# A change to a kernel

A Trainium2 kernel in raw Bass. Each change is traced through the code before it is run; then its result is given, and at the end why.

## The inputs

The reference program's inputs, by name, type and shape:

~~~text
L0_attn_x: float32 [8, 1024, 256]
L0_attn_A: float32 [256, 16, 16]
L0_attn_Bm: float32 [256, 16]
L0_attn_Cm: float32 [256, 16]
L0_attn_Dm: float32 [256]
L0_attn_ln_w: float32 [256]
L0_attn_ln_b: float32 [256]
L0_attn_W_out: float32 [256, 256]
L0_attn_b_out: float32 [256]
L0_ffn_router_weight: float32 [8, 256]
L0_ffn_correction_bias: float32 [8]
L0_ffn_w_gate: float32 [8, 256, 128]
L0_ffn_w_up: float32 [8, 256, 128]
L0_ffn_w_down: float32 [8, 128, 256]
L0_ffn_sw_gate: float32 [256, 128]
L0_ffn_sw_up: float32 [256, 128]
L0_ffn_sw_down: float32 [128, 256]
L1_attn_w_qkv: float32 [768, 256]
L1_attn_w_o: float32 [256, 256]
L1_ffn_wg: float32 [256, 8]
L1_ffn_w1: float32 [8, 256, 1024]
L1_ffn_b1: float32 [8, 1024]
L1_ffn_w2: float32 [8, 1024, 256]
L1_ffn_b2: float32 [8, 256]
~~~

## The kernel

This version passes the check below. Parts that the changes do not touch are left out, as marked.

~~~python
import concourse.bass as bass
from concourse import mybir
from contextlib import ExitStack
class Steps:
    def __init__(self, eng, sem):
        self.eng, self.sem, self.n, self.trip, self.per, self.base, self.first = eng, sem, 0, None, 0, 0, 0
    def mark(self, ins):
        ins.then_inc(self.sem, 1)
        self.n += 1
    def value(self):
        return self.n if self.trip is None else self.trip * self.per + (self.n - self.first * self.per)
    def settle(self):
        self.eng.wait_ge(self.sem, self.value())
    def run(self, ins):
        self.mark(ins)
        self.settle()
# ... lines 17 to 24 left out
):
    f32, f32r, bf16 = mybir.dt.float32, mybir.dt.float32r, mybir.dt.bfloat16
    u32, i32 = mybir.dt.uint32, mybir.dt.int32
    ALU, ACT, AX = mybir.AluOpType, mybir.ActivationFunctionType, mybir.AxisListType
    ds = bass.ds
    P = 128
    NB, S, D = x_in.shape
    TB = S // P
    NT = NB * TB
    N = NB * S
    ST = A_in.shape[1]
    CG = P // ST
    NG = D // CG
    DK = D // P
    E, _, I = wg_in.shape
# ... lines 40 to 42 left out
    ROW = D + 2
    Q0 = 2 * NT + E
# ... lines 45 to 60 left out
    ctx = ExitStack()
    with ctx:
        def sb(name, shape, dt=f32, c=ctx):
            return c.enter_context(nc.sbuf_tensor(name, shape, dt))
# ... lines 65 to 67 left out
        def sem(name):
            if name not in sems:
                sems[name] = ctx.enter_context(nc.semaphore(name))
            return sems[name]
        ident = sb("ident", [P, P])
        flip = sb("flip", [P, P])
        tri = sb("tri", [P, P], bf16)
        ones_b = sb("ones_b", [P, P], bf16)
        mask8 = sb("mask8", [P, CG])
        warm = sb("warm", [P, 1])
        half_neg = sb("half_neg", [P, TB])
        zeros = sb("zeros", [P, 2 * ROW])
        part = sb("part", [P, 1])
# ... lines 81 to 83 left out
        rw = sb("rw", [P, DK, E])
# ... lines 85 to 87 left out
        tile_e = sb("tile_e", [1, Q0], i32)
        ef = sb("ef", [P, Q0])
        vq = sb("vq", [P, Q0])
        tq = sb("tq", [P, Q0])
        mv = sb("mv", [P, 2, TB, 2])
# ... lines 93 to 110 stand in the diff
        dcg = sb("dcg", [CG, NG], f32, cB)
        gt = sb("gt", [P, NG, NB, TB], f32, cB)
        cB.close()
        cK = ExitStack()
        kev = sb("kev", [CG, NG, P], f32, cK)
        cK.close()
        cG = ExitStack()
        gs = sb("gs", [NT, D * ST], f32, cG)
        cG.close()
# ... lines 120 to 128 left out
        idxu = sb("idxu", [P, 4, 1], u32)
        cX = ExitStack()
        xn = sb("xn", [P, NT, ROW], f32, cX)
        sgu = sb("sgu", [P, DK, 2 * I], f32, cX)
# ... lines 133 to 150 stand in the diff
        nvq = sb("nvq", [P, Q0], f32, cQ)
        i64 = sb("i64", [P, NT], f32, cQ)
        se = [sb(f"se{i}", [P, E], f32, cQ) for i in range(6)]
        cQ.close()
        th = sb("th", [P, TR, CG, P], f32, cS)
        vst = sb("vst", [P, 2, P], f32, cS)
        hb = sb("hb", [P, 2, CG, NT], f32, cS)
        cS.close()
# ... lines 159 to 161 left out
        cM = ExitStack()
# ... lines 163 to 170 left out
        cM.close()
        cE = ExitStack()
# ... lines 173 to 204 left out
        cE.close()
        cE1.close()
        cX.close()
        cF = ExitStack()
# ... lines 209 to 222 left out
        cF.close()
        cO = ExitStack()
        ol = sb("ol", [P, 2, 4, 2, D], f32, cO)
        oo = sb("oo", [P, 2, 4, D], f32, cO)
        cO.close()
# ... lines 228 to 237 stand in the diff
                    sp.dma_start(rw[:, k, :], rw_in[:, k * P:(k + 1) * P].rearrange("e p -> p e")).then_inc(sem("rw_in"), 16)
                for j, v in enumerate((lnw_in, lnb_in)):
                    sp.dma_start(cols[:, 2 * j:2 * j + 2], v.rearrange("(k p) -> p k", p=P)).then_inc(sem("cols_in"), 16)
                with sp.Fori(0, NB // 2) as t:
# ... lines 242 to 251 stand in the diff
                    sp.dma_start(sgu[:, :, k * I:(k + 1) * I], wd.rearrange("(k p) i -> p k i", p=P)).then_inc(sem("shared_in"), 16)
                sp.dma_start(sdn[:, :], swd_in).then_inc(sem("shared_in"), 16)
                sp.dma_start(bo[:, :], bout_in.partition_broadcast(P)).then_inc(sem("shared_in"), 16)
                sp.wait_ge(sem("zeros"), 1)
                with sp.Fori(0, Q0 // 2) as j:
                    sp.dma_start(disp_fill[:, ds(2 * j, 2), :], zeros[:, :].rearrange("p (a c) -> p a c", a=2)).then_inc(sem("filled0"), 16)
                sp.dma_start(kpad.rearrange("(a p) c -> p a c", p=P), zeros[:, 0:4 * P].rearrange("p (a c) -> p a c", a=2)).then_inc(sem("kpad_zero"), 16)
                sp.wait_ge(sem("kpad_zero"), 16)
# ... lines 260 to 265 stand in the diff
                with sp.Fori(1, NG // TR) as t:
                    for r in range(TR):
                        sp.wait_ge(sem("y_ps"), t * TR + (r - TR + 1))
                        sp.dma_start(th[:, r, :, :], toep[ds(t * TR + r, 1)].rearrange("o s l i -> s (o l) i")).then_inc(sem(f"th_in{r}"), 16)
                sp.wait_ge(sem("y_ps"), NG)
                for j, w in enumerate((Wout_in, wqkv_in[2 * D:3 * D, :], wo_in)):
# ... lines 272 to 277 left out
                with sp.Fori(1, Q0 // 8) as t:
# ... lines 279 to 284 left out
                def end_load(t, r):
                    if not isinstance(t, int) or r:
# ... lines 287 to 291 left out
                with sp.Fori(1, NB) as t:
# ... lines 293 to 297 left out
                def rows(n, r, first):
# ... lines 299 to 304 left out
                with sp.Fori(1, NBLK // 2) as n:
                    for r in range(2):
                        rows(n * 2 + r, r, False)
# ... lines 308 to 312 left out
                with sp.Fori(1, NB) as t:
# ... lines 314 to 317 left out
        def _(pool):
            for j, (ap, v) in enumerate(((ident, 0.0), (flip, 0.0), (tri, 1.0), (ones_b, 1.0), (mask8, 1.0), (half_neg, -0.5), (zeros, 0.0))):
# ... lines 320 to 325 left out
            nc.gpsimd.affine_select(out=ident[:, :], in_=ident[:, :], compare_op=ALU.not_equal, fill=1.0, base=0,
# ... lines 327 to 329 left out
            nc.gpsimd.affine_select(out=tri[:, :], in_=tri[:, :], compare_op=ALU.is_gt, fill=0.0, base=0,
                                    pattern=[[1, P]], channel_multiplier=-1).then_inc(sem("consts"), 1)
            nc.gpsimd.affine_select(out=mask8[:, :], in_=mask8[:, :], compare_op=ALU.is_ge, fill=0.0, base=0,
                                    pattern=[[-ST, CG]], channel_multiplier=1).then_inc(sem("consts"), 1)
            pool.wait_ge(sem("consts"), 4)
            nc.gpsimd.affine_select(out=mask8[:, :], in_=mask8[:, :], compare_op=ALU.is_gt, fill=0.0, base=ST,
                                    pattern=[[ST, CG]], channel_multiplier=-1).then_inc(sem("consts"), 1)
            io = dict(allow_small_or_imprecise_dtypes=True)
            nc.gpsimd.iota(part[:, :], [[0, 1]], base=0, channel_multiplier=1, **io).then_inc(sem("consts"), 1)
# ... lines 339 to 348 stand in the diff
            nc.gpsimd.iota(i64[:, :], [[P, NT]], base=0, channel_multiplier=0, **io).then_inc(sem("iotas"), 1)
            pool.wait_ge(sem("routed0"), 1)
            pool.wait_ge(sem("xn_done"), NB)
            pool.wait_ge(sem("filled0"), 16 * (Q0 // 2))
            for i in range(NT):
                for k in range(2):
                    nc.gpsimd.indirect_dma_start(disp, bass.IndirectOffsetOnAxis(ap=slot_u[:, i, k:k + 1], axis=0),
                                                 xn[:, i, :], None).then_inc(sem("dispatched0"), 16)
            pool.wait_ge(sem("dispatched0"), 16 * 2 * NT)
            pool.sem_inc(sem("scattered0"), 1)
            with pool.Fori(0, Q0 // 8) as t:
# ... lines 360 to 365 left out
            for r in range(2):
                pool.wait_ge(sem(f"e_out{r}"), 64 * (Q0 // 8))
# ... lines 368 to 374 left out
            def pows(k, n):
                pool.wait_ge(sem(("z_var", "x1_var")[k]), n + 1)
                nc.gpsimd.tensor_tensor(erstd[:, k, :], evar[:, k, :], half_neg[:, 0:4], ALU.pow).then_inc(sem(("z_rstd", "x1_rstd")[k]), 1)
            def put1(b, half):
                pool.wait_ge(sem("slot1"), b + 1)
                for i in range(b * TB + half * 4, b * TB + half * 4 + 4):
                    nc.gpsimd.indirect_dma_start(disp, bass.IndirectOffsetOnAxis(ap=slot1[:, i, 0:1], axis=0),
                                                 xn[:, i, :], None).then_inc(sem("dispatched1"), 16)
            pows(0, 0)
            for n in range(2 * NB):
                pool.wait_ge(sem("xg_in"), 16 * (n + 1))
                nc.gpsimd.tensor_tensor(xg[:, :, :], xg[:, :, :], xn[:, 4 * n:4 * n + 4, 0:D], ALU.add).then_inc(sem("xg_sum"), 1)
                pool.wait_ge(sem("xg_sum"), 2 * n + 1)
                nc.gpsimd.tensor_tensor(xg[:, :, :], xg[:, :, :], bo[:, :].unsqueeze(1).broadcast_to([P, 4, D]), ALU.add).then_inc(sem("xg_sum"), 1)
# ... lines 389 to 396 left out
            for i in range(NT):
                nc.gpsimd.indirect_dma_start(disp, bass.IndirectOffsetOnAxis(ap=slot1[:, i, 1:2], axis=0),
                                             xn[:, i, :], None).then_inc(sem("dispatched1"), 16)
# ... lines 400 to 440 left out
            with pool.Fori(0, E // 2 - 1) as t:
                for r in range(2):
                    expert(t * 2 + r, r)
            expert(E - 2, 0)
            expert(E - 1, 1, True)
            pool.wait_ge(sem("f_out"), 64 * NBLK)
# ... lines 447 to 490 stand in the diff
            def out_pair(t):
                for r in range(2):
# ... lines 493 to 499 stand in the diff
                    nc.scalar.activation(yb[:, :, ds(t * 2 * CG + r * CG, CG)], view(6 + r, "p (l i) -> p i l", l=CG), ACT.Copy).then_inc(sem("y_done"), 1)
            out_pair(0)
            with act.Fori(1, NG // 2) as t:
                out_pair(t)
            nc.scalar.activation(warm[:, :], part[:, :], ACT.Silu).then_inc(sem("warm"), 1)
            def expert0(q, r, parts=(0, 1, 2)):
                if 0 in parts:
                    act.wait_ge(sem("eT_ps"), q + 1)
                    if not isinstance(q, int) or q >= 2:
                        act.wait_ge(sem("eg_ps"), q - 1)
                    nc.scalar.activation(eT[:, r, :, :], bank[r][:, 0:DK * P].rearrange("p (k m) -> p k m", k=DK), ACT.Copy).then_inc(sem("eT"), 1)
                if 1 in parts and (not isinstance(q, int) or q >= 1):
                    act.wait_ge(sem("eg_ps"), q)
                    if not isinstance(q, int) or q >= 3:
                        act.wait_ge(sem("eh"), q - 2)
                    nc.scalar.activation(esg[:, 1 - r, :], bank[3 - r][:, 0:I], ACT.Silu).then_inc(sem("esg"), 1)
                if 2 in parts and (not isinstance(q, int) or q >= 2):
                    act.wait_ge(sem("ehT_ps"), q - 1)
                    if not isinstance(q, int) or q >= 4:
                        act.wait_ge(sem("ey_ps"), q - 3)
                    nc.scalar.activation(ehT[:, r, :], bank[4 + r][:, 0:P], ACT.Copy).then_inc(sem("ehT"), 1)
            for q in range(8):
                expert0(q, q % 2)
            with act.Fori(1, Q0 // 8) as t:
                for a in range(8):
                    expert0(t * 8 + a, a % 2)
            expert0(Q0, Q0 % 2, (1, 2))
            expert0(Q0 + 1, (Q0 + 1) % 2, (2,))
            def end_copy(n):
                if not isinstance(n, int) or n >= 1:
                    act.wait_ge(sem("xT_ps"), n)
                    act.wait_ge(sem("xs4"), n)
                act.sem_inc(sem("act_passed"), 1)
                nc.scalar.activation(xs4[:, :, :], xn[:, ds(n * 4, 4), 0:D], ACT.Copy).then_inc(sem("xs4"), 1)
            def end_xT(n):
# ... lines 535 to 537 left out
                for k in range(DK):
                    nc.scalar.activation(xT4[:, k, :], bank[k][:, :], ACT.Copy).then_inc(sem("xT4"), 1)
            def end_gelu(n):
# ... lines 541 to 543 left out
                for k in range(DK):
                    nc.scalar.activation(gT4[:, k, :], bank[k][:, :], ACT.Gelu, bias=cols[:, 2 + k:3 + k],
                                         scale=cols[:, k:k + 1]).then_inc(sem("gT4"), 1)
# ... lines 547 to 551 left out
            def end_rows(n):
                act.wait_ge(sem("n4"), n + 1)
                act.sem_inc(sem("act_passed"), 1)
                nc.scalar.activation(xn[:, ds(n * 4, 4), 0:D], n4[:, :, :], ACT.Copy).then_inc(sem("xn1"), 1)
            def end_nT(n, b, r):
                for j in range(2):
# ... lines 558 to 561 left out
                    act.sem_inc(sem("act_passed"), 1)
# ... lines 563 to 578 left out
            act.wait_ge(sem("ey_ps"), Q0)
# ... lines 580 to 592 left out
            nc.scalar.activation(warm[:, :], part[:, :], ACT.Relu).then_inc(sem("warm"), 1)
            def high(n):
                act.wait_ge(sem("fT_ps"), n + 1)
                act.wait_ge(sem("h_ps"), n * HK)
                for k in range(DK):
                    nc.scalar.activation(fTh[:, k, :], bank[k][:, :], ACT.Copy).then_inc(sem("fTh"), 1)
            def hidden(e, n, j):
# ... lines 600 to 602 left out
                act.sem_inc(sem("act_passed"), 1)
                nc.scalar.activation(hf[:, j % 2, :], bank[2 + j % 2][:, :], ACT.Relu, bias=b1c[:, ds(e, 1), j]).then_inc(sem("hf"), 1)
            act.wait_ge(sem("fT_ps"), 1)
            for k in range(DK):
                nc.scalar.activation(fTh[:, k, :], bank[k][:, :], ACT.Copy).then_inc(sem("fTh"), 1)
# ... lines 608 to 613 left out
            with act.Fori(0, E - 1) as e:
# ... lines 615 to 619 left out
            nc.scalar.activation(gates1[:, :, 0], rdiff[:, :], ACT.Sigmoid, scale=-1.0).then_inc(sem("gates1"), 1)
            nc.scalar.activation(gates1[:, :, 1], rdiff[:, :], ACT.Sigmoid).then_inc(sem("gates1"), 1)
# ... lines 622 to 624 left out
            with act.Fori(0, NB) as t:
# ... lines 626 to 628 left out
                act.wait_ge(sem(f"stored{r}"), 16 * NB)
        @block.tensor
        def _(pe):
# ... lines 632 to 737 stand in the diff
                last = nc.tensor.matmul(bank[o // 512][0:NT, o % 512:o % 512 + ST], xn[:, :, d],
                                        pt[:, d // CG, (d % CG) * ST:(d % CG + 1) * ST], start=True, stop=True)
            last.then_inc(sem("g_ps"), 1)
            pe.wait_ge(sem("gs"), D * ST // 512)
            for g in range(NG):
                last = nc.tensor.transpose(bank[g // 8][:, (g % 8) * NT:(g % 8 + 1) * NT], gs[:, g * P:(g + 1) * P], ident[0:NT, 0:NT])
            last.then_inc(sem("gt_ps"), 1)
            with pe.Fori(0, TB - 1) as c:
                pe.wait_ge(sem("states"), c + 1)
                for g in range(NG):
                    last = nc.tensor.matmul(bank[5][:, g * NB:(g + 1) * NB], blk(bd1, g),
                                            hs[:, g, :, ds(c, 1)].rearrange("p b o -> p (b o)"), start=True, stop=True)
                last.then_inc(sem("step_ps"), 1)
            def out_pair(u, h2):
                t = u * 2 + h2
                for r in range(2):
                    pe.wait_ge(sem("vst"), t * 2 + (r + 1))
                    pe.wait_ge(sem("hb"), t * 2 + (r + 1))
                    if not isinstance(t, int) or t:
                        pe.wait_ge(sem("y_done"), t * 2 + (r - 1))
                    nc.tensor.matmul(bank[6 + r][:, :], vst[:, r, :], hb[:, r, :, :].rearrange("p l i -> p (l i)"),
                                     start=True, stop=False, skip_group_check=True)
                    pe.wait_ge(sem(f"th_in{2 * h2 + r}"), u * 16 + 16)
                    for l in range(CG):
                        last = nc.tensor.matmul(bank[6 + r][:, l * NT:(l + 1) * NT], th[:, 2 * h2 + r, l, :],
                                                xn[:, :, ds(t * 2 * CG + (r * CG + l), 1)].rearrange("p i o -> p (i o)"),
                                                start=False, stop=(l == CG - 1), skip_group_check=True)
# ... lines 765 to 767 left out
            with pe.Fori(1, NG // TR) as u:
# ... lines 769 to 801 left out
            def back0(q, r):
# ... lines 803 to 805 left out
                nc.tensor.transpose(bank[4 + r][:, 0:P], eh[:, r, :], ident[:, :]).then_inc(sem("ehT_ps"), 1)
# ... lines 807 to 834 left out
            def end_turn(n, src, turned, ready, free, freed, done):
                pe.wait_ge(sem(ready), n + 1)
# ... lines 837 to 841 left out
                last.then_inc(sem(done), 1)
# ... lines 843 to 878 left out
            def end_ranks(b):
# ... lines 880 to 883 left out
                nc.tensor.matmul(bank[7][:, P + w:P + 2 * w], ones_b[:, :], mm, start=True, stop=True).then_inc(sem("rk_ps"), 1)
# ... lines 885 to 898 left out
            pe.wait_ge(sem("ey"), Q0)
# ... lines 900 to 942 left out
            def down2(e, n, r, par):
                pe.wait_ge(sem("w_split"), e * 4 + 4)
                pe.wait_ge(sem("fy_free"), n + 1)
                for j in range(HK):
                    pe.wait_ge(sem("h_lo"), n * HK + (j + 3))
                    for a in range(4):
                        o = bank[4 + 2 * par + a // 2][:, (a % 2) * D:(a % 2 + 1) * D]
                        hh, hl = hTh[:, j, a * P:(a + 1) * P], hTl[:, j, a * P:(a + 1) * P]
                        for i, (x, y) in enumerate(((hh, w2h), (hh, w2l), (hl, w2h))):
# ... lines 952 to 962 left out
            with pe.Fori(0, E // 2 - 1) as t:
# ... lines 964 to 970 left out
        def _(dve):
            v = nc.vector
            for r in range(2):
# ... lines 974 to 979 stand in the diff
                    st.mark(v.bn_stats(bst[:, r, j, :], xl[:, r, j, :]))
                st.settle()
                dve.sem_inc(sem("dve_passed"), 1)
                for j in range(TB):
                    st.mark(v.bn_aggr(mv[:, r, j, :], bst[:, r, j, :]))
                st.settle()
                st.run(v.tensor_scalar(vare[:, r, :], mv[:, r, :, 1], EPS, None, ALU.add))
                dve.sem_inc(sem("ln0_var"), 1)
                dve.wait_ge(sem("ln0_rstd"), t * 2 + (r + 1))
                if not isinstance(t, int):
                    dve.wait_ge(sem("tp_ready"), t * TB + (r - 1) * (TB // 2))
                    dve.wait_ge(sem("xn_done"), t * 2 + (r - 1))
                for j in range(TB):
                    st.mark(v.tensor_scalar(nst[:, r, j, :], xl[:, r, j, :], mv[:, r, j, 0:1], rstd[:, r, j:j + 1],
                                            ALU.subtract, ALU.mult))
                st.settle()
                dve.sem_inc(sem("ln0_rows"), 1)
                dve.sem_inc(sem(f"x_free{r}"), 1)
            for r in range(2):
                ln_batch(0, r)
            with dve.Fori(1, NB // 2) as t:
                st.enter(t, 2 * (3 * TB + 1), 1)
                for r in range(2):
                    ln_batch(t, r)
            st.leave(NB // 2 - 1)
            c = st
            sg, sc, t2, t3, t4, t5, t6 = rt
            G2 = E // 2
            H2 = G2 // 2
            def bce(ap):
                return ap.unsqueeze(1).broadcast_to([P, NT, E])
# ... lines 1011 to 1018 left out
            dve.wait_ge(sem("sig0"), 1)
# ... lines 1020 to 1043 left out
            dve.sem_inc(sem("chosen0"), 1)
# ... lines 1045 to 1052 left out
            dve.wait_ge(sem("ranks0"), 1)
# ... lines 1054 to 1060 left out
            c.run(v.tensor_tensor_scan(out=flat(run), data0=flat(one), data1=flat(tot), initial=0.0, op0=ALU.mult, op1=ALU.add))
# ... lines 1062 to 1065 left out
            c.run(v.tensor_tensor(flat(tot).rearrange(et, e=E), cnt[:, :].unsqueeze(2).broadcast_to([P, E, NT]),
                                  i64[:, :].unsqueeze(1).broadcast_to([P, E, NT]), ALU.is_gt))
            c.run(v.tensor_reduce(tiles[:, :], flat(tot).rearrange(et, e=E), AX.X, ALU.add))
            c.run(v.memset(tmp8[:, :], 1.0))
            c.run(v.tensor_tensor_scan(out=ends[:, :], data0=tmp8[:, :], data1=tiles[:, :], initial=0.0, op0=ALU.mult, op1=ALU.add))
            c.run(v.tensor_tensor(starts[:, :], ends[:, :], tiles[:, :], ALU.subtract))
            c.run(v.tensor_scalar(base8[:, :], starts[:, :], float(P), None, ALU.mult))
            c.run(v.tensor_tensor(t6[:, :, :], view(0, "p (t e) -> p t e", e=E), flat(run).rearrange("p (e t) -> p t e", e=E), ALU.add))
            c.run(v.tensor_tensor(t6[:, :, :], t6[:, :, :], bce(base8[:, :]), ALU.add))
            for k, oh in enumerate((oh0, oh1)):
                c.run(v.tensor_tensor(oh[:, :, :], oh[:, :, :], t6[:, :, :], ALU.mult))
                c.run(v.tensor_reduce(r1[5][:, :, k], oh[:, :, :], AX.X, ALU.add))
            c.run(v.tensor_copy(slot_u[:, :, :], r1[5][:, :, :]))
            dve.sem_inc(sem("routed0"), 1)
            qe = [P, Q0, E]
            c.run(v.tensor_tensor(q8[:, :, :], iq[:, :].unsqueeze(2).broadcast_to(qe), ends[:, :].unsqueeze(1).broadcast_to(qe), ALU.is_ge))
            c.run(v.tensor_reduce(ef[:, :], q8[:, :, :], AX.X, ALU.add))
# ... lines 1083 to 1085 left out
            c.run(v.tensor_tensor(q8[:, :, :], ef[:, :].unsqueeze(2).broadcast_to(qe), iota8[:, :].unsqueeze(1).broadcast_to(qe), ALU.is_equal))
            c.run(v.tensor_tensor(q8[:, :, :], q8[:, :, :], tmp8[:, :].unsqueeze(1).broadcast_to(qe), ALU.mult))
            c.run(v.tensor_reduce(nvq[:, :], q8[:, :, :], AX.X, ALU.add))
            c.run(v.tensor_tensor(nvq[:, :], nvq[:, :], iq128[:, :], ALU.subtract))
# ... lines 1090 to 1137 stand in the diff
            for j in range(4):
                w.mark(v.tensor_copy(gt[:, 8 * j:8 * j + 8, :, :].rearrange("p g b t -> p (g b t)"), bank[j][:, :]))
            w.settle()
            with dve.Fori(0, TB - 1) as t:
                dve.wait_ge(sem("step_ps"), t + 1)
                v.tensor_tensor(hs[:, :, :, ds(t + 1, 1)].rearrange("p g b o -> p (g b) o"), bank[5][:, 0:NG * NB].unsqueeze(2),
                                gt[:, :, :, ds(t, 1)].rearrange("p g b o -> p (g b) o"), ALU.add).then_inc(sem("states"), 1)
            dve.wait_ge(sem("states"), TB)
            def spread(t):
                for r in range(2):
                    if not isinstance(t, int):
                        dve.wait_ge(sem("y_ps"), t * 2 + (r - 1))
                    sh = [P, CG, NT]
                    v.tensor_tensor(hb[:, r, :, :], hs[:, ds(t * 2 + r, 1), :, :].rearrange("p o b t -> p o (b t)").broadcast_to(sh),
                                    mask8[:, :].unsqueeze(2).broadcast_to(sh), ALU.mult).then_inc(sem("hb"), 1)
            spread(0)
            with dve.Fori(1, NG // 2) as t:
                spread(t)
            for j, w in enumerate((woT, wvT, waT)):
                dve.wait_ge(sem("wT_ps"), j + 1)
                v.tensor_copy(w[:, :, :].rearrange("p k d -> p (k d)"), bank[j][:, :]).then_inc(sem("wT"), 1)
            z = st
            def numbers(u, r, t):
# ... lines 1161 to 1163 left out
                z.run(v.tensor_tensor(idx[:, :], idx[:, :], vq[:, ds(u * 4, 4)], ALU.mult))
                z.run(v.tensor_tensor(eidx[:, r, :, 0], idx[:, :], tq[:, ds(u * 4, 4)], ALU.add))
                dve.sem_inc(sem("e_idxu"), 1)
            def expert0(q, a, t, parts=(0, 1)):
                loop = not isinstance(q, int)
                r = a % 2
                if 0 in parts:
# ... lines 1171 to 1173 left out
                    v.tensor_tensor(eh[:, r, :], bank[2 + r][:, I:2 * I], esg[:, r, :], ALU.mult).then_inc(sem("eh"), 1)
# ... lines 1175 to 1217 left out
            def end_hidden(n):
# ... lines 1219 to 1221 left out
                v.tensor_tensor(hT4[:, :], sl4[:, :], bank[3][:, :], ALU.mult).then_inc(sem("hT4"), 1)
# ... lines 1223 to 1254 left out
            v0, v1, key0, key1, ps0, va = (x[:, :] for x in k1[0:6])
# ... lines 1256 to 1309 left out
            dve.wait_ge(sem("ey"), Q0)
# ... lines 1311 to 1346 left out
            for b in range(NB):
                dve.wait_ge(sem("att_ps"), b + 1)
                rows_ = yb[:, b * TB:(b + 1) * TB, :]
                v.tensor_tensor(rows_, rows_, bank[5 + b % 2][:, 0:D].unsqueeze(1).broadcast_to([P, TB, D]), ALU.add).then_inc(sem("att_add"), 1)
# ... lines 1351 to 1446 left out
~~~

## The check

Each version is built for the chip and then run in the instruction-level simulator with its race detector on. The run must end, and the outputs must be finite and agree with the reference within bounds. A version can fail by a data race, a semaphore race, a deadlock, NaN or inf, wrong values, a read of memory that it has not written, or a refusal by the build. The simulator fills memory that was never written with NaN and refuses most reads of bytes that still belong to an earlier tile. The race detector takes semaphore waits and drains, with what follows from them, as order. Queue order serves between TensorE's matmuls and transposes, except in the row-tile case below; on another engine it does not order a compute instruction's write after an earlier compute instruction's read, whatever the distance. It also counts as data races, when nothing orders them, two engines on one PSUM bank and 32-partition quadrant, reads included; two matmuls from different row tiles of one tiling mode into one bank and quadrant; and two Pool instructions in which different Q7 cores both read or both write the same 16 partitions, the cores being counted from each operand's start partition. A wait on an engine's compute instruction covers its earlier compute instructions. Most reads of SBUF or PSUM bytes last written under another tensor's name are refused, padding included.

## Change 1, to the kernel above

~~~diff
--- before.py
+++ after.py
@@ -93,18 +93,11 @@
         bst = sb("bst", [P, 2, TB, 6])
         vare = sb("vare", [P, 2, TB])
         rstd = sb("rstd", [P, 2, TB])
-        cR = ExitStack()
-        xl = sb("xl", [P, 2, TB, D], f32, cR)
-        nst = sb("nst", [P, 2, TB, D], f32, cR)
-        xt = sb("xt", [P, 2, 2, DK, P], f32, cR)
-        cR.close()
         cB = ExitStack()
         bd0 = sb("bd0", [P, NG, CG, ST], f32, cB)
         bd1 = sb("bd1", [P, NG, CG, ST], f32, cB)
-        ur = sb("ur", [P, NG, P], f32, cB)
+        ur = sb("ur", [P, NG, P + ST], f32, cB)
         pt = ur
-        c0 = sb("c0", [P, NG, ST], f32, cB)
-        c1 = sb("c1", [P, NG, ST], f32, cB)
         bcg = sb("bcg", [2 * NG, P], f32, cB)
         bc = sb("bc", [P, 2 * NG], f32, cB)
         bbd = sb("bbd", [P, NG, CG], f32, cB)
@@ -133,18 +126,25 @@
         sdn = sb("sdn", [P, D], f32, cX)
         bo = sb("bo", [P, D], f32, cX)
         cW = ExitStack()
+        xl = sb("xl", [P, 2, TB, D], f32, cW)
+        cW.close()
+        cW = ExitStack()
         wgu = sb("wgu", [P, E * DK, 2 * I], f32, cW)
         cW.close()
         cE1 = ExitStack()
         yl = sb("yl", [P, 2, 4, 2, D], f32, cE1)
         cS = ExitStack()
-        vv = sb("vv", [P, NG, P], f32, cS)
+        vv = sb("vv", [P, NG, P + ST], f32, cS)
         hs = sb("hs", [P, NG, NB, TB], f32, cS)
+        cR = ExitStack()
+        nst = sb("nst", [P, 2, TB, D], f32, cR)
+        xt = sb("xt", [P, 2, 2, DK, P], f32, cR)
+        cR.close()
         cQ = ExitStack()
         rt = [sb(f"rt{i}", [P, NT, E], f32, cQ) for i in range(7)]
         mb = sb("mb", [P, NT, E], bf16, cQ)
         r1 = [sb(f"r1_{i}", [P, NT, 2], f32, cQ) for i in range(6)]
-        q8 = sb("q8", [P, Q0, E], f32, cQ)
+        q8 = gt[:, :, :, :].rearrange("p g b t -> p (g b t)")[:, 0:Q0 * E].rearrange("p (q e) -> p q e", e=E)
         iq = sb("iq", [P, Q0], f32, cQ)
         iq128 = sb("iq128", [P, Q0], f32, cQ)
         trq = sb("trq", [P, Q0], f32, cQ)
@@ -228,10 +228,31 @@
         bank = [pb(f"bank{i}", [P, 512]) for i in range(8)]
         def view(i, pat, **k):
             return bank[i][:, :].rearrange(pat, **k)
+        LV = 7
+        chunks = []
+        for lv in range(LV):
+            gr = NG // 2
+            while gr * ((1 << lv) + ST) > 512:
+                gr //= 2
+            chunks += [(lv, g, gr) for g in range(0, NG, gr)]
+        def level(lv):
+            return [(n, g, gr) for n, (l, g, gr) in enumerate(chunks) if l == lv]
+        def spread_done(n):
+            return sum(2 + CG + (2 if lv < LV - 1 else 0) for lv, _, _ in chunks[0:n + 1])
+        def before(n):
+            lv, g, gr = chunks[n]
+            own = [i for i, g0, gr0 in level(lv - 1) if g0 < g + gr] if lv else []
+            return max(own + [n - 2])
+        plan = [("batch", 0), ("batch", 1)]
+        for b in range(2, NB - 1):
+            plan += [("level", b - 2), ("batch", b)]
+        plan += [("batch", NB - 1), ("level", LV - 2), ("level", LV - 1)]
         block = ctx.enter_context(nc.Block())
         disp_fill = disp[0:TRASH, :].rearrange("(a p) c -> p a c", p=P)
         @block.sync
         def _(sp):
+            sp.dma_start(bcg[0:NG, :], Bm_in.rearrange("(g l) n -> g (l n)", l=CG)).then_inc(sem("state_in"), 16)
+            sp.dma_start(bcg[NG:2 * NG, :], Cm_in.rearrange("(g l) n -> g (l n)", l=CG)).then_inc(sem("state_in"), 16)
             sp.dma_start(cb[:, :], cb_in.partition_broadcast(P)).then_inc(sem("cb_in"), 16)
             with nc.allow_non_contiguous_dma(reason="small"):
                 for k in range(DK):
@@ -242,10 +263,9 @@
                     for r in range(2):
                         sp.wait_ge(sem(f"x_free{r}"), t + 1)
                         sp.dma_start(xl[:, r, :, :], x_v[ds(2 * t + r, 1)].rearrange("o p t d -> p (o t) d")).then_inc(sem(f"x_in{r}"), 16)
-                sp.dma_start(bcg[0:NG, :], Bm_in.rearrange("(g l) n -> g (l n)", l=CG)).then_inc(sem("state_in"), 16)
-                sp.dma_start(bcg[NG:2 * NG, :], Cm_in.rearrange("(g l) n -> g (l n)", l=CG)).then_inc(sem("state_in"), 16)
-                sp.dma_start(dcg[:, :], Dm_in.rearrange("(g l) -> l g", l=CG)).then_inc(sem("state_in"), 16)
-                sp.dma_start(c0[:, :, :], A_in.rearrange("(g l) n m -> (l n) g m", l=CG)).then_inc(sem("state_in"), 16)
+                sp.dma_start(dcg[:, :], Dm_in.rearrange("(g l) -> l g", l=CG)).then_inc(sem("dcg_in"), 16)
+                for r in range(2):
+                    sp.wait_ge(sem(f"x_free{r}"), NB // 2 + 1)
                 for k, wd in ((0, wg_in), (1, wu_in)):
                     sp.dma_start(wgu[:, :, k * I:(k + 1) * I], wd.rearrange("e (k p) i -> p (e k) i", p=P)).then_inc(sem("wgu_in"), 16)
                 for k, wd in ((0, swg_in), (1, swu_in)):
@@ -260,6 +280,7 @@
                 sp.wait_ge(sem("kernels"), 1)
                 sp.dma_start(kpad[:, 0:P].rearrange("(g l) j -> l g j", l=CG), kev[:, :, :]).then_inc(sem("kpad_in"), 16)
                 sp.wait_ge(sem("kpad_in"), 16)
+                sp.wait_ge(sem("routed0"), 2)
                 toep = bass.AP(kpad.tensor, 0, [[CG * 2 * P, NG], [1, P], [2 * P, CG], [1, P]])
                 for r in range(TR):
                     sp.dma_start(th[:, r, :, :], toep[r]).then_inc(sem(f"th_in{r}"), 16)
@@ -339,10 +360,21 @@
             nc.gpsimd.iota(iota8[:, :], [[1, E]], base=0, channel_multiplier=0, **io).then_inc(sem("consts"), 1)
             nc.gpsimd.iota(w8[:, :], [[-1, E]], base=E, channel_multiplier=0, **io).then_inc(sem("consts"), 1)
             nc.gpsimd.iota(xn[:, :, D:D + 1], [[2 * P, NT], [0, 1]], base=0, channel_multiplier=2, **io).then_inc(sem("consts"), 1)
-            with pool.Fori(0, NB // 2) as t:
-                for r in range(2):
-                    pool.wait_ge(sem("ln0_var"), t * 2 + (r + 1))
-                    nc.gpsimd.tensor_tensor(rstd[:, r, :], vare[:, r, :], half_neg[:, :], ALU.pow).then_inc(sem("ln0_rstd"), 1)
+            for what, i in plan:
+                if what == "batch":
+                    pool.wait_ge(sem("ln0_var"), i + 1)
+                    nc.gpsimd.tensor_tensor(rstd[:, i % 2, :], vare[:, i % 2, :], half_neg[:, :], ALU.pow).then_inc(sem("ln0_rstd"), 1)
+                elif i < LV - 1:
+                    for n, g, gr in level(i):
+                        pool.wait_ge(sem("spread"), spread_done(n - 1) + 2)
+                        pool.wait_ge(sem("v_ps"), n + 1)
+                        full = [P, gr, CG, ST]
+                        nc.gpsimd.tensor_tensor(bd0[:, g:g + gr, :, :], ur[:, g:g + gr, P:].unsqueeze(2).broadcast_to(full),
+                                                mask8[:, :].unsqueeze(1).unsqueeze(3).broadcast_to(full), ALU.mult).then_inc(sem("bd0"), 1)
+            pool.wait_ge(sem("k_out"), NG // 4)
+            pool.wait_ge(sem("dcg_in"), 16)
+            nc.gpsimd.tensor_tensor(kev[:, :, P - 1], kev[:, :, P - 1], dcg[:, :], ALU.add).then_inc(sem("kernels"), 1)
+            pool.wait_ge(sem("logits0"), 1)
             nc.gpsimd.iota(iq[:, :], [[1, Q0]], base=0, channel_multiplier=0, **io).then_inc(sem("iotas"), 1)
             nc.gpsimd.iota(iq128[:, :], [[P, Q0]], base=0, channel_multiplier=0, **io).then_inc(sem("iotas"), 1)
             nc.gpsimd.iota(trq[:, :], [[P, Q0]], base=2 * N, channel_multiplier=1, **io).then_inc(sem("iotas"), 1)
@@ -447,44 +479,50 @@
             pool.sem_inc(sem("f_stored"), 1)
         @block.scalar
         def _(act):
+            with nc.allow_non_contiguous_dma(reason="rows of a state matrix"):
+                act.dma_start(ur[:, :, P:], A_in.rearrange("(g l) n m -> (l n) g m", l=CG)).then_inc(sem("state_in"), 16)
             act.wait_ge(sem("consts"), 9)
-            nc.scalar.activation(warm[:, :], part[:, :], ACT.Sigmoid).then_inc(sem("warm"), 1)
-            def ln_batch(t, r):
-                act.wait_ge(sem("ln0_rows"), t * 2 + (r + 1))
-                act.sem_inc(sem("act_passed"), 1)
-                nc.scalar.activation(xn[:, ds(t * 2 * TB + r * TB, TB), 0:D], nst[:, r, :, :], ACT.Copy).then_inc(sem("xn_done"), 1)
+            for c in range(NG // 4):
+                act.wait_ge(sem("at_ps"), c + 1)
+                nc.scalar.activation(bd1[:, 4 * c:4 * c + 4, :, :].rearrange("p g l m -> p (g l m)"), bank[3 + c % 2][:, :], ACT.Copy).then_inc(sem("at_bd"), 1)
+            act.wait_ge(sem("v0"), 1)
+            nc.scalar.activation(vv[:, :, P - 1:P], bank[7][:, 2 * NG:3 * NG].unsqueeze(2), ACT.Copy).then_inc(sem("v_first"), 1)
+            def ln_batch(b):
+                act.wait_ge(sem("ln0_rows"), b + 1)
+                nc.scalar.activation(xn[:, b * TB:(b + 1) * TB, 0:D], nst[:, b % 2, :, :], ACT.Copy).then_inc(sem("xn_done"), 1)
                 for h in range(TB // 2):
-                    act.wait_ge(sem("tp_ready"), t * TB + (r * TB // 2 + h + 1))
-                    if not isinstance(t, int) or r or h >= 2:
-                        act.wait_ge(sem("xt_used"), t * TB + (r * TB // 2 + h - 1))
+                    n = b * TB // 2 + h
+                    act.wait_ge(sem("tp_ready"), n + 1)
+                    if n >= 2:
+                        act.wait_ge(sem("xt_used"), n - 1)
                     nc.scalar.activation(xt[:, h % 2, :, :, :], view(h % 2, "p (a c m) -> p a c m", a=2, c=DK), ACT.Copy).then_inc(sem("xt_ready"), 1)
-            for r in range(2):
-                ln_batch(0, r)
-            with act.Fori(1, NB // 2) as t:
-                for r in range(2):
-                    ln_batch(t, r)
-            act.wait_ge(sem("logits0"), 1)
-            nc.scalar.activation(rt[0][:, :, :], view(2, "p (a c) -> p a c", c=E), ACT.Sigmoid).then_inc(sem("sig0"), 1)
-            act.wait_ge(sem("a_bd"), 1)
-            sq = view(4, "p (g m) -> p g m", g=NG)
-            act.wait_ge(sem("v0"), 1)
-            nc.scalar.activation(vv[:, :, P - 1:P], view(6, "p (g m) -> p g m", g=NG)[:, :, 0:1], ACT.Copy).then_inc(sem("v_cols"), 1)
-            nv = 0
-            for lv in range(7):
+            def spread_level(lv):
                 m = 1 << lv
-                g = min(NG, 512 // m)
-                for c in range(NG // g):
-                    nv += 1
-                    act.wait_ge(sem("v_ps"), nv)
-                    nc.scalar.activation(vv[:, c * g:(c + 1) * g, P - 2 * m:P - m],
-                                         bank[6][:, 0:g * m].rearrange("p (g m) -> p g m", m=m), ACT.Copy).then_inc(sem("v_cols"), 1)
-                if lv < 6:
-                    act.wait_ge(sem("sq"), lv + 1)
-                    nc.scalar.activation(c0[:, :, :], view(3, "p (g m) -> p g m", g=NG), ACT.Copy).then_inc(sem("sq_c0"), 1)
+                for n, g, gr in level(lv):
+                    for side, to, ready in ((0, ur, "u_ps"), (1, vv, "v_ps")):
+                        ps = bank[3 + 2 * (n % 2) + side][:, 0:gr * (m + ST)].rearrange("p (g w) -> p g w", g=gr)
+                        act.wait_ge(sem(ready), n + 1)
+                        nc.scalar.activation(to[:, g:g + gr, P - 2 * m:P - m], ps[:, :, 0:m], ACT.Copy).then_inc(sem("spread"), 1)
+                        if lv < LV - 1:
+                            nc.scalar.activation(to[:, g:g + gr, P:], ps[:, :, m:], ACT.Copy).then_inc(sem("spread"), 1)
                     for l in range(CG):
-                        nc.scalar.activation(bd0[:, :, l, :], view(3, "p (g m) -> p g m", g=NG), ACT.Copy,
-                                             scale=mask8[:, l:l + 1]).then_inc(sem("sq_bd0"), 1)
+                        nc.scalar.activation(bd1[:, g:g + gr, l, :], ps[:, :, m:], ACT.Copy, scale=mask8[:, l:l + 1]).then_inc(sem("spread"), 1)
+            for what, i in plan:
+                if what == "batch":
+                    ln_batch(i)
+                else:
+                    spread_level(i)
+                if (what, i) == ("batch", NB - 1):
+                    act.wait_ge(sem("logits0"), 1)
+                    nc.scalar.activation(rt[0][:, :, :], view(2, "p (a c) -> p a c", c=E), ACT.Sigmoid).then_inc(sem("sig0"), 1)
+            for c in range(NG // 4):
+                act.wait_ge(sem("k_ps"), c + 1)
+                nc.scalar.activation(kev[:, 4 * c:4 * c + 4, :].rearrange("p g j -> p (g j)"), bank[3 + c % 2][0:CG, :], ACT.Copy).then_inc(sem("k_out"), 1)
+            for c in range(NG // 4):
+                act.wait_ge(sem("pt_ps"), c + 1)
+                nc.scalar.activation(pt[:, 4 * c:4 * c + 4, 0:P], bank[5 + c % 2][:, :].rearrange("p (g j) -> p g j", g=4), ACT.Copy).then_inc(sem("pt"), 1)
             act.wait_ge(sem("g_ps"), 1)
+            act.wait_ge(sem("routed0"), 2)
             act.wait_ge(sem("kpad_in"), 16)
             for c in range(D * ST // 512):
                 nc.scalar.activation(gs[:, c * 512:(c + 1) * 512], bank[c][0:NT, :], ACT.Copy).then_inc(sem("gs"), 1)
@@ -493,7 +531,7 @@
                     if not isinstance(t, int):
                         act.wait_ge(sem("y_ps"), t * 2 + (r - 1))
                         act.sem_inc(sem("act_passed"), 1)
-                    nc.scalar.activation(vst[:, r:r + 1, :], vv[:, ds(t * 2 + r, 1), :], ACT.Copy).then_inc(sem("vst"), 1)
+                    nc.scalar.activation(vst[:, r:r + 1, :], vv[:, ds(t * 2 + r, 1), 0:P], ACT.Copy).then_inc(sem("vst"), 1)
                 for r in range(2):
                     act.wait_ge(sem("y_ps"), t * 2 + (r + 1))
                     act.sem_inc(sem("act_passed"), 1)
@@ -632,106 +670,94 @@
             pe.wait_ge(sem("consts"), 9)
             pe.wait_ge(sem("rw_in"), 16 * DK)
             NH2 = TB // 2
-            def turn(t, r, h):
-                if not isinstance(t, int) or r or h >= 2:
-                    pe.wait_ge(sem("xt_ready"), t * TB + (r * NH2 + h - 1))
+            def turn(b, h):
+                n = b * NH2 + h
+                if n >= 2:
+                    pe.wait_ge(sem("xt_ready"), n - 1)
                 if h == 0:
-                    pe.wait_ge(sem("ln0_rows"), t * 2 + (r + 1))
+                    pe.wait_ge(sem("ln0_rows"), b + 1)
                 for a in range(2):
                     for c in range(DK):
                         last = nc.tensor.transpose(bank[h % 2][:, (a * DK + c) * P:(a * DK + c + 1) * P],
-                                                   nst[:, r, 2 * h + a, c * P:(c + 1) * P], ident[:, :])
+                                                   nst[:, b % 2, 2 * h + a, c * P:(c + 1) * P], ident[:, :])
                 last.then_inc(sem("tp_ready"), 1)
-            def logit(t, r, h):
-                pe.wait_ge(sem("xt_ready"), t * TB + (r * NH2 + h + 1))
+            def logit(b, h):
+                pe.wait_ge(sem("xt_ready"), b * NH2 + h + 1)
                 for a in range(2):
-                    o = (t * 2 + r) * TB * E + (2 * h + a) * E
+                    o = (b * TB + 2 * h + a) * E
                     for c in range(DK):
-                        last = nc.tensor.matmul(bank[2][:, ds(o, E)], xt[:, h % 2, a, c, :], rw[:, c, :],
+                        last = nc.tensor.matmul(bank[2][:, o:o + E], xt[:, h % 2, a, c, :], rw[:, c, :],
                                                 start=(c == 0), stop=(c == DK - 1))
                 last.then_inc(sem("xt_used"), 1)
-            def batch(t, r):
-                turn(t, r, 0)
+            def batch(b):
+                turn(b, 0)
                 for h in range(NH2):
                     if h + 1 < NH2:
-                        turn(t, r, h + 1)
-                    logit(t, r, h)
-            batch(0, 0)
-            batch(0, 1)
-            with pe.Fori(1, NB // 2) as t:
-                for r in range(2):
-                    batch(t, r)
-            pe.wait_ge(sem("xt_used"), NB * NH2)
-            pe.sem_inc(sem("logits0"), 1)
-            pe.wait_ge(sem("chosen0"), 1)
-            nc.tensor.matmul(bank[0][:, :], tri[:, :], mb[:, :, :].rearrange("p a e -> p (a e)"), start=True, stop=True)
-            nc.tensor.matmul(bank[1][:, :], ones_b[:, :], mb[:, :, :].rearrange("p a e -> p (a e)"), start=True, stop=True).then_inc(sem("ranks0"), 1)
+                        turn(b, h + 1)
+                    logit(b, h)
             def blk(t, g):
                 return t[:, g, :, :].rearrange("p l m -> p (l m)")
-            pe.wait_ge(sem("state_in"), 64)
-            nc.tensor.transpose(bank[5][:, 0:2 * NG], bcg[:, :], ident[0:2 * NG, 0:2 * NG]).then_inc(sem("bc_ps"), 1)
+            def double(lv):
+                m = 1 << lv
+                for n, g0, gr in level(lv):
+                    w, need = m + ST, before(n)
+                    if need >= 0:
+                        pe.wait_ge(sem("spread"), spread_done(need))
+                    if lv:
+                        pe.wait_ge(sem("bd0"), max(i for i, g, _ in level(lv - 1) if g < g0 + gr) + 1)
+                    for side, mat, cols_, done in ((0, bd1, ur, "u_ps"), (1, bd0, vv, "v_ps")):
+                        wm = m if side == 0 and lv == LV - 1 else w
+                        for i in range(gr):
+                            last = nc.tensor.matmul(bank[3 + 2 * (n % 2) + side][:, i * w:i * w + wm], blk(mat, g0 + i),
+                                                    cols_[:, g0 + i, P - m:P - m + wm], start=True, stop=True)
+                        last.then_inc(sem(done), 1)
+            pe.wait_ge(sem("state_in"), 48)
+            nc.tensor.transpose(bank[7][:, 0:2 * NG], bcg[:, :], ident[0:2 * NG, 0:2 * NG]).then_inc(sem("bc_ps"), 1)
             pe.wait_ge(sem("a_bd"), 1)
-            pe.wait_ge(sem("bc"), 1)
             for c in range(NG // 4):
                 if c >= 2:
                     pe.wait_ge(sem("at_bd"), c - 1)
                 for g in range(4):
                     last = nc.tensor.transpose(bank[3 + c % 2][:, g * P:(g + 1) * P], blk(bd0, 4 * c + g), ident[:, :])
                 last.then_inc(sem("at_ps"), 1)
+            pe.wait_ge(sem("bc"), 1)
             for g in range(NG):
-                last = nc.tensor.matmul(bank[6][:, g * ST:g * ST + 1], blk(bd0, g), bc[:, NG + g:NG + g + 1], start=True, stop=True)
+                last = nc.tensor.matmul(bank[7][:, 2 * NG + g:2 * NG + g + 1], blk(bd0, g), bc[:, NG + g:NG + g + 1], start=True, stop=True)
             last.then_inc(sem("v0"), 1)
-            nu = nv = 0
-            pe.wait_ge(sem("at_bd"), NG // 4)
-            pe.wait_ge(sem("c1_first"), 1)
-            for lv in range(7):
-                m = 1 << lv
-                if lv:
-                    pe.wait_ge(sem("sq_bd0"), CG * lv)
-                    pe.wait_ge(sem("sq_bd1"), 2 * lv)
-                    pe.wait_ge(sem("sq_c0"), lv)
-                for g in range(NG):
-                    nc.tensor.matmul(bank[4][:, g * ST:(g + 1) * ST], blk(bd0, g), c1[:, g, :], start=True, stop=True)
-                if lv < 6:
-                    for g in range(NG):
-                        last = nc.tensor.matmul(bank[3][:, g * ST:(g + 1) * ST], blk(bd1, g), c0[:, g, :], start=True, stop=True)
-                gr = min(NG, 512 // m)
-                for c in range(NG // gr):
-                    pe.wait_ge(sem("u_cols"), nu + 1)
-                    for g in range(gr):
-                        gg = c * gr + g
-                        last = nc.tensor.matmul(bank[5][:, g * m:(g + 1) * m], blk(bd1, gg), ur[:, gg, P - m:P], start=True, stop=True)
-                    last.then_inc(sem("u_ps"), 1)
-                    nu += 1
-                    pe.wait_ge(sem("v_cols"), nv + 1)
-                    for g in range(gr):
-                        gg = c * gr + g
-                        last = nc.tensor.matmul(bank[6][:, g * m:(g + 1) * m], blk(bd0, gg), vv[:, gg, P - m:P], start=True, stop=True)
-                    last.then_inc(sem("v_ps"), 1)
-                    nv += 1
-                pe.wait_ge(sem("v_ps"), nv)
-                pe.sem_inc(sem("sq"), 1)
-            pe.wait_ge(sem("v_cols"), nv + 1)
+            for what, i in plan:
+                if what == "batch":
+                    batch(i)
+                    if i == NB - 1:
+                        pe.wait_ge(sem("xt_used"), NB * NH2)
+                        pe.sem_inc(sem("logits0"), 1)
+                else:
+                    if i == 0:
+                        pe.wait_ge(sem("at_bd"), NG // 4)
+                        pe.wait_ge(sem("v_first"), 1)
+                        pe.wait_ge(sem("c1_first"), 1)
+                    double(i)
+            pe.wait_ge(sem("chosen0"), 1)
+            nc.tensor.matmul(bank[0][:, :], tri[:, :], mb[:, :, :].rearrange("p a e -> p (a e)"), start=True, stop=True)
+            nc.tensor.matmul(bank[1][:, :], ones_b[:, :], mb[:, :, :].rearrange("p a e -> p (a e)"), start=True, stop=True).then_inc(sem("ranks0"), 1)
+            pe.wait_ge(sem("spread"), spread_done(len(chunks) - 1))
             for c in range(NG // 4):
                 if c >= 2:
                     pe.wait_ge(sem("k_out"), c - 1)
                 for g in range(4):
                     gg = 4 * c + g
-                    nc.tensor.matmul(bank[c % 2][0:CG, (g + 1) * P - 1:(g + 1) * P], bbd[:, gg, :], bc[:, NG + gg:NG + gg + 1], start=True, stop=True)
-                    last = nc.tensor.matmul(bank[c % 2][0:CG, g * P:(g + 1) * P - 1], bbd[:, gg, :], vv[:, gg, 1:P], start=True, stop=True)
+                    nc.tensor.matmul(bank[3 + c % 2][0:CG, (g + 1) * P - 1:(g + 1) * P], bbd[:, gg, :], bc[:, NG + gg:NG + gg + 1], start=True, stop=True)
+                    last = nc.tensor.matmul(bank[3 + c % 2][0:CG, g * P:(g + 1) * P - 1], bbd[:, gg, :], vv[:, gg, 1:P], start=True, stop=True)
                 last.then_inc(sem("k_ps"), 1)
-            pe.wait_ge(sem("u_cols"), nu + 1)
             for c in range(NG // 4):
                 if c >= 2:
                     pe.wait_ge(sem("pt"), c - 1)
-                else:
-                    pe.wait_ge(sem("u_cols"), nu + 1)
                 for g in range(4):
-                    last = nc.tensor.transpose(bank[2 + c % 2][:, g * P:(g + 1) * P], ur[:, 4 * c + g, :], ident[:, :])
+                    last = nc.tensor.transpose(bank[5 + c % 2][:, g * P:(g + 1) * P], ur[:, 4 * c + g, 0:P], ident[:, :])
                 last.then_inc(sem("pt_ps"), 1)
             pe.wait_ge(sem("pt"), NG // 4)
             pe.wait_ge(sem("k_out"), NG // 4)
-            pe.wait_ge(sem("sq_bd1"), 14)
+            pe.wait_ge(sem("routed0"), 1)
+            pe.wait_ge(sem("sig0"), 1)
             pe.wait_ge(sem("xn_done"), NB)
             for d in range(D):
                 o = d * ST
@@ -974,6 +1000,21 @@
                 dve.sem_inc(sem(f"x_free{r}"), 1)
             st = Steps(dve, sem("dve_steps"))
             dve.wait_ge(sem("consts"), 9)
+            dve.wait_ge(sem("state_in"), 48)
+            w = st
+            full = [P, NG, CG, ST]
+            w.run(v.tensor_tensor(bd0[:, :, :, :], ur[:, :, P:].unsqueeze(2).broadcast_to(full),
+                                  mask8[:, :].unsqueeze(1).unsqueeze(3).broadcast_to(full), ALU.mult))
+            dve.sem_inc(sem("a_bd"), 1)
+            dve.wait_ge(sem("bc_ps"), 1)
+            w.run(v.tensor_copy(bc[:, :], bank[7][:, 0:2 * NG]))
+            w.mark(v.tensor_copy(ur[:, :, P - 1], bc[:, 0:NG]))
+            fb = [P, NG, CG]
+            w.run(v.tensor_tensor(bbd[:, :, :], bc[:, 0:NG].unsqueeze(2).broadcast_to(fb), mask8[:, :].unsqueeze(1).broadcast_to(fb), ALU.mult))
+            dve.sem_inc(sem("bc"), 1)
+            dve.wait_ge(sem("at_bd"), NG // 4)
+            w.run(v.tensor_reduce(vv[:, :, P:], bd1[:, :, :, :].rearrange("p g l m -> p g m l"), AX.X, ALU.add))
+            dve.sem_inc(sem("c1_first"), 1)
             def ln_batch(t, r):
                 dve.wait_ge(sem(f"x_in{r}"), t * 16 + 16)
                 for j in range(TB):
@@ -1090,48 +1131,7 @@
             c.run(v.tensor_scalar(vq[:, :], nvq[:, :], part[:, 0:1], None, ALU.is_gt))
             c.run(v.tensor_tensor(tq[:, :], vq[:, :], trq[:, :], ALU.mult))
             c.run(v.tensor_tensor(tq[:, :], trq[:, :], tq[:, :], ALU.subtract))
-            dve.wait_ge(sem("state_in"), 64)
-            w = st
-            full = [P, NG, CG, ST]
-            msk = mask8[:, :].unsqueeze(1).unsqueeze(3).broadcast_to(full)
-            w.run(v.tensor_tensor(bd0[:, :, :, :], c0[:, :, :].unsqueeze(2).broadcast_to(full), msk, ALU.mult))
-            dve.sem_inc(sem("a_bd"), 1)
-            dve.wait_ge(sem("bc_ps"), 1)
-            w.run(v.tensor_copy(bc[:, :], bank[5][:, 0:2 * NG]))
-            w.mark(v.tensor_copy(ur[:, :, P - 1], bc[:, 0:NG]))
-            fb = [P, NG, CG]
-            w.run(v.tensor_tensor(bbd[:, :, :], bc[:, 0:NG].unsqueeze(2).broadcast_to(fb), mask8[:, :].unsqueeze(1).broadcast_to(fb), ALU.mult))
-            dve.sem_inc(sem("bc"), 1)
-            dve.sem_inc(sem("u_cols"), 1)
-            for cc in range(NG // 4):
-                dve.wait_ge(sem("at_ps"), cc + 1)
-                v.tensor_copy(bd1[:, 4 * cc:4 * cc + 4, :, :].rearrange("p g l m -> p (g l m)"), bank[3 + cc % 2][:, :]).then_inc(sem("at_bd"), 1)
-            dve.wait_ge(sem("at_bd"), NG // 4)
-            w.run(v.tensor_reduce(c1[:, :, :], bd1[:, :, :, :].rearrange("p g l m -> p g m l"), AX.X, ALU.add))
-            dve.sem_inc(sem("c1_first"), 1)
-            nu = 0
-            for lv in range(7):
-                m = 1 << lv
-                g = min(NG, 512 // m)
-                for cc in range(NG // g):
-                    nu += 1
-                    dve.wait_ge(sem("u_ps"), nu)
-                    v.tensor_copy(ur[:, cc * g:(cc + 1) * g, P - 2 * m:P - m],
-                                  bank[5][:, 0:g * m].rearrange("p (g m) -> p g m", m=m)).then_inc(sem("u_cols"), 1)
-                dve.wait_ge(sem("sq"), lv + 1)
-                sq = view(4, "p (g m) -> p g m", g=NG)
-                v.tensor_copy(c1[:, :, :], sq).then_inc(sem("sq_bd1"), 1)
-                v.tensor_tensor(bd1[:, :, :, :], sq.unsqueeze(2).broadcast_to(full), msk, ALU.mult).then_inc(sem("sq_bd1"), 1)
-            for cc in range(NG // 4):
-                dve.wait_ge(sem("k_ps"), cc + 1)
-                v.tensor_copy(kev[:, 4 * cc:4 * cc + 4, :].rearrange("p g j -> p (g j)"), bank[cc % 2][0:CG, :]).then_inc(sem("k_out"), 1)
-            dve.wait_ge(sem("k_out"), NG // 4)
-            dve.wait_ge(sem("state_in"), 64)
-            w.run(v.tensor_tensor(kev[:, :, P - 1], kev[:, :, P - 1], dcg[:, :], ALU.add))
-            dve.sem_inc(sem("kernels"), 1)
-            for cc in range(NG // 4):
-                dve.wait_ge(sem("pt_ps"), cc + 1)
-                v.tensor_copy(pt[:, 4 * cc:4 * cc + 4, :].rearrange("p g j -> p (g j)"), bank[2 + cc % 2][:, :]).then_inc(sem("pt"), 1)
+            dve.sem_inc(sem("routed0"), 1)
             w.run(v.memset(hs[:, :, :, 0], 0.0))
             dve.sem_inc(sem("states"), 1)
             dve.wait_ge(sem("gt_ps"), 1)
~~~

### Trace

1. Hunks in order.
- SBUF: xl moves under wgu (cW). nst and xt move above hs in cS and share bytes with cQ. c0 and c1 become columns P: of ur and vv. q8 becomes a view of gt.
- Python helpers: chunks, spread_done, before, plan.
- SP: bcg loads first, dcg on its own semaphore, x_free waits before wgu, routed0 wait before th.
- Pool: rstd by plan, bd0 per chunk, the kev add, iotas after logits0.
- ACT: loads A, drains bd1 transposes, v0, levels, k and pt.
- PE: banks 3 to 6 for levels, 7 for bc and v0.
- DVE: state setup before the layer norm, routed0 raised twice.

2. Constants. bank[2] viewed with E gives NT*E = 512, and gs has D*ST/512 banks. The code fits NT=64, E=8, D=256, ST=16, CG=8, NG=32, TB=8, NB=8, Q0=136. The plan is then batches 0, 1, then level 0, batch 2, ..., level 4, batch 6, batch 7, levels 5 and 6. Every level 0..6 occurs once.

3. Space. vv grows to 32*144*4 = 18432 B and hs is 8192. cR is 16384+4096 = 20480. cQ is 14336+1024+3072+4*544+256+192 = 21056. th, vst and hb take 21504. The cS top is 48128, against 16384+8192+25408 = 49984 before. cB loses 4096 and gains 2048. xl is 16384 B, equal to yl, which holds that place later. No growth.

4. Does wgu overwrite a live xl? x_free{r} gets one initial increment and one per batch of four: 5. SP waits `NB // 2 + 1` = 5, and each batch's increment follows st.settle() on the reads.

5. cQ over nst and xt. ACT writes rt[0] after logits0. PE raises it after xt_used 32, so all logits are done. These needed xt_ready 32, which covers ACT's earlier xn copies, and PE's nst transposes precede. Pool's iotas wait for logits0 as well. DVE writes after sig0 are covered. Lines 1011-1018, ahead of the sig0 wait, are left out, so a write there cannot be judged.

6. th over cQ: SP waits routed0 at 2, raised after the last tq run has settled. vst sits over r1; ACT waits routed0 2 too. hb is written by DVE after its own settled steps. q8 uses 1088 of gt's 2048 elements under gt's name, and gt is rewritten by DVE only after those steps.

7. Setup. state_in receives 16+16 from SP and 16 from ACT; waits ask 48. DVE builds bd0 from ur[:, :, P:], the bytes the ACT-issued DMA wrote. PE transposes bcg to bank 7 columns 0..63; DVE copies it; PE writes columns 64..95 only after bc, so the bank has one user. ACT reads it after v0. bd1 transposes in banks 3/4 at c=2 wait at_bd 1, at c=7 wait 6: the round two back has been read.

8. Steps counter: five marks precede the layer norm.

9. Chunk sizes: m=1..16 give gr=16 (16*32=512 at m=16), m=32 gives 8 (384), m=64 gives 4 (320). That is 10+4+8 = 22 chunks. Increments per chunk on ACT: two column copies, two P: copies below level 6, and eight bd1 copies: 12, or 10 last. This equals spread_done.

10. Arithmetic. Side 0 is bd1^T times ur[P-m:P+ST], giving new u columns and new c0. Side 1 is bd0^T times vv, giving v and new c1. After the side loop ps is side 1, so bd1 takes masked c1, as the removed code did from bank 4. Pool makes bd0 from ur[:, :, P:]. At level 6 side 0 writes m columns per group and ACT reads only 0:m; side 1 writes 80, and all are read.

11. PE bank reuse. n=2 needs before=0, waits spread 12; n=3 needs 1, waits 24; n=10 needs 8; n=14 needs 12; n=21 needs 19. Always at least n-2, so bank pairs 3/4 and 5/6 are drained before rewriting. bd0 waits: n=2 waits 1, n=10 waits 9, n=14 waits 11, n=16 waits 12, each matching the covering chunk.

12. Could ACT overwrite ur[P:] while Pool reads it for the previous level? ACT waits for u_ps of n, and PE issued that only after bd0 of the covering chunk. Could Pool overwrite bd0 under PE? `pool.wait_ge(sem("v_ps"), n + 1)` says no. Pool's source is ready at spread_done(n-1)+2, the first two side-0 copies. bd1 is overwritten only after v_ps of n, which also covers u. DVE's initial reduction of bd1 is closed by c1_first.

13. Deadlock. Pool, ACT and PE follow one plan, and DVE batch b needs rstd b, tp_ready 4(b-1) and xn_done b-1, all from batches b-2 or earlier. Level b-2 needs only batches through b-1. After the plan PE waits chosen0, then makes k. Pool waits k_out before the iotas. A DVE wait on iotas before chosen0 would close a cycle; lines 1020-1043 are left out. The printed uses of i64 and iq follow ranks0, where the order is sound: PE raises ranks0 before k and needs nothing further from DVE until routed0.

14. Tail. kev lies on bd0; ACT writes it after k_ps, which follows level 6 on PE. All 512 columns are written by the 127-wide and 1-wide matmuls. Pool adds dcg after k_out 8 and dcg_in 16; SP reads after kernels. k uses banks 3/4 and pt 5/6, after spread reaches its final value. pt overwrites ur per four groups after pt_ps, and those groups have been transposed. gs over kev waits kpad_in.

15. The g matmuls take all banks: 0/1 closed by routed0 1, 2 by sig0, 3/4 by k_out 8, 5/6 by pt 8, and 7 by v_first. pt's stride of 144 is indexed by name, so columns stay in 0:P. ACT's vst read of vv, which ACT itself wrote, is ordered through g_ps. PSUM is never touched by Pool, as the Trainium skill's PSUM page requires. The Vector and Scalar operands keep fp32 and at most four dimensions.

16. Removed warm and act_passed increments: no printed wait counts either; unseen lines stay unjudged.

17. Weighing: no printed line gives a fault. The riskiest new access is Pool's bd0 write from ur[:, :, P:] between PE's reads, closed by the v_ps wait and PE's bd0 wait. The remaining doubt is the unseen DVE lines around sig0 and the iotas wait. The forecast is a pass.

Verdict before the run: it passes the check (chance of passing: 84 in 100).

### Result

The version passed the check.

## Why change 1 passed

A near version failed with a data race:

~~~text
RaceCondition: Single-core race (core 0)
WRITE(th) without proper synchronization with prior op READ(rt0) which is DVE instruction #232, but this WRITE is only synchronized with DVE instructions through #229. The current op is SDMA packets on HWDGE queue of SP (qSPDynamicHW) engines 0,1,2,3,4,5,6,7,8,9,10,11,12,13,14,15 (#91 on engine 0).
Prior Instruction I-9776 : DVE TensorTensor wait:S[dve_steps]>=231 out=[dt.float32@rt6_set:[[512, 128], [1, 512]]] in=[dt.float32@rt5_set:[[512, 128], [1, 512]], dt.float32@rt0_set:[[512, 128], [1, 512]]] op=AluOpType.mult  update:S[dve_steps]++1
[cut]
~~~

From that version to this one:

~~~diff
--- before.py
+++ after.py
@@ -281,4 +281,5 @@
                 sp.dma_start(kpad[:, 0:P].rearrange("(g l) j -> l g j", l=CG), kev[:, :, :]).then_inc(sem("kpad_in"), 16)
                 sp.wait_ge(sem("kpad_in"), 16)
+                sp.wait_ge(sem("routed0"), 2)
                 toep = bass.AP(kpad.tensor, 0, [[CG * 2 * P, NG], [1, P], [2 * P, CG], [1, P]])
                 for r in range(TR):
@@ -522,4 +523,5 @@
                 nc.scalar.activation(pt[:, 4 * c:4 * c + 4, 0:P], bank[5 + c % 2][:, :].rearrange("p (g j) -> p g j", g=4), ACT.Copy).then_inc(sem("pt"), 1)
             act.wait_ge(sem("g_ps"), 1)
+            act.wait_ge(sem("routed0"), 2)
             act.wait_ge(sem("kpad_in"), 16)
             for c in range(D * ST // 512):
@@ -1130,4 +1132,5 @@
             c.run(v.tensor_tensor(tq[:, :], vq[:, :], trq[:, :], ALU.mult))
             c.run(v.tensor_tensor(tq[:, :], trq[:, :], tq[:, :], ALU.subtract))
+            dve.sem_inc(sem("routed0"), 1)
             w.run(v.memset(hs[:, :, :, 0], 0.0))
             dve.sem_inc(sem("states"), 1)
~~~

The place that broke in the near version was `th`. It occupies the bytes of the closed `cQ` scratch, beginning with `rt0`, while DVE routing is still running. The change moved the state setup and levels 0 to 4 ahead of that routing, with levels 5 and 6 beside it, and took the kernels' copies and the add of `dcg` off DVE. `kernels` is now raised by Pool after `k_out`. That chain passes through PE, whose k matmuls come after `pe.wait_ge(sem("chosen0"), 1)`. So `kpad_in` can complete while DVE still has routing steps left. In the removed code DVE raised `kernels` itself, after all its routing, and this protected `th`.

SP now runs `sp.wait_ge(sem("routed0"), 2)` before loading `th`. The second increment, `dve.sem_inc(sem("routed0"), 1)`, follows the settled `c.run` that computes `tq`, so every routing read is complete.

The near version lacks both lines, and also ACT's `act.wait_ge(sem("routed0"), 2)`, which step 6 ties to `vst` over `r1`. Its message names the pair: the SP DMA writes `th` while DVE instruction #232 reads `rt0`, and the write is ordered only through #229. The route to #229 is likely `chosen0`; those DVE lines are left out. The deciding rule is the check's: semaphore waits and drains give order, and sharing bytes between names gives none. The Trainium skill's overview likewise calls unsynced concurrent access to the same memory a real hazard. A late routing read could get Toeplitz data on a chip; that is not run.

The trace in hindsight. The forecast was right. Step 6 decided it: it put `th` over `cQ` and closed the overlap with `routed0` at 2, raised after the last `tq` run. Step 17 instead ranked Pool's `bd0` write as riskiest; that access is closed too, but it is not the one the near run exposed.

One statement is false. Step 13 says "all from batches b-2 or earlier" of a list that includes rstd b. `pool.wait_ge(sem("ln0_var"), i + 1)` ties rstd b to batch b itself. Only `tp_ready` 4(b-1) and `xn_done` b-1 fit the words.

Steps 5, 8, 13 and 16 left doubts on unseen lines: an early write to `cQ`, `enter` and `leave`, an iotas wait before `chosen0`, and removed increments. The pass settles these for the check.

To carry over. When a change moves a producer ahead of other work, find each later write that relied on that producer's old place for order, and check that a wait now covers the last read of any scratch whose bytes it reuses.
